# A change to a kernel

A Trainium2 kernel in Tile for eight cores. Each change is traced through the code before it is run; then its result is given, and at the end why.

## The inputs

From the reference program:

~~~python
kernel_name = 'mk_seq_preln_d1_jaxref_r8_45be99'
~~~

The reference program's inputs, by name, type and shape, before any split over the cores:

~~~text
L0_attn_x: bfloat16 [4, 512, 256]
L0_attn_Wq: bfloat16 [256, 2048]
L0_attn_Wk: bfloat16 [256, 512]
L0_attn_Wv: bfloat16 [256, 512]
L0_attn_Wo: bfloat16 [2048, 256]
L0_attn_gq: bfloat16 [128]
L0_attn_gk: bfloat16 [128]
L0_ffn_w_router: bfloat16 [8, 256]
L0_ffn_wg: bfloat16 [8, 640, 256]
L0_ffn_wu: bfloat16 [8, 640, 256]
L0_ffn_wd: bfloat16 [8, 256, 640]
L0_ffn_sg: bfloat16 [2, 640, 256]
L0_ffn_su: bfloat16 [2, 640, 256]
L0_ffn_sd: bfloat16 [2, 256, 640]
~~~

## The kernel

This version passes the check below.

~~~python
from concourse import bass, mybir
ACT = mybir.ActivationFunctionType
ALU = mybir.AluOpType
AX = mybir.AxisListType
BF = mybir.dt.bfloat16
FH = mybir.dt.float16
F32 = mybir.dt.float32
I32 = mybir.dt.int32
U32 = mybir.dt.uint32
REDO_AT = 4
NOSYNC = mybir.DependencyInfo(mybir.DependencyClass.NoSync, mybir.DependencyReason.DATA)
def input_shard_spec():
    return {"L0_attn_x": (("core_a", "core_b"), None, None)}
def kernel(tc, ins, outs):
    nc = tc.nc
    out = outs[0]
    x = ins["L0_attn_x"]
    Wq, Wk, Wv, Wo = (ins["L0_attn_" + n] for n in ("Wq", "Wk", "Wv", "Wo"))
    gq, gk = ins["L0_attn_gq"], ins["L0_attn_gk"]
    wr = ins["L0_ffn_w_router"]
    wg, wu, wd = ins["L0_ffn_wg"], ins["L0_ffn_wu"], ins["L0_ffn_wd"]
    sg, su, sd = ins["L0_ffn_sg"], ins["L0_ffn_su"], ins["L0_ffn_sd"]
    V, S, G, T = nc.vector, nc.scalar, nc.gpsimd, nc.tensor
    pid = nc.partition_id()
    par = pid % 2
    with tc.sbuf_pool(name="w", bufs=1) as wp, tc.sbuf_pool(name="aw", bufs=2) as aw, tc.psum_pool(name="ps", bufs=1) as ps:
        ap = wp
        S.preload_act_table_set("natural_log_exp_and_others")
        x_sb = ap.tile([128, 4, 256], BF, name="x_sb")
        xr = x[0].rearrange("(j p) h -> p j h", p=128)
        nc.sync.dma_start(out=x_sb[:, 0:2], in_=xr[:, 0:2])
        nc.sync.dma_start(out=x_sb[:, 2:4], in_=xr[:, 2:4])
        g_col = wp.tile([128, 2], BF, name="g_col")
        nc.gpsimd.dma_start(out=g_col[:, 0:1], in_=gq[:].rearrange("(p o) -> p o", o=1))
        nc.gpsimd.dma_start(out=g_col[:, 1:2], in_=gk[:].rearrange("(p o) -> p o", o=1))
        wk_sb = ap.tile([128, 2, 512], BF, name="wk_sb")
        wv_sb = ap.tile([128, 2, 512], BF, name="wv_sb")
        wq_sb = ap.tile([128, 2, 2048], BF, name="wq_sb", tag="t10")
        wo_sb = ap.tile([128, 16, 256], BF, name="wo_sb")
        nc.sync.dma_start(out=wk_sb[:], in_=Wk[:, :].rearrange("(k p) c -> p k c", p=128))
        wqr = Wq[:, :].rearrange("(k p) c -> p k c", p=128)
        for c in range(2):
            nc.sync.dma_start(out=wq_sb[:, :, c * 1024 : (c + 1) * 1024], in_=wqr[:, :, c * 1024 : (c + 1) * 1024])
        nc.sync.dma_start(out=wv_sb[:], in_=Wv[:, :].rearrange("(k p) c -> p k c", p=128))
        nc.sync.dma_start(out=wo_sb[:], in_=Wo[:, :].rearrange("(k p) c -> p k c", p=128))
        WgS = wp.tile([128, 2, 1280], BF, name="WgS")
        WuS = wp.tile([128, 2, 1280], BF, name="WuS")
        WdS = wp.tile([128, 5, 512], BF, name="WdS")
        Wg = wp.tile([128, 2, 5120], BF, name="Wg")
        Wu = wp.tile([128, 2, 5120], BF, name="Wu")
        Wd = wp.tile([128, 5, 2048], BF, name="Wd")
        def bank(nm, shape=(128, 512), dt=F32):
            return ps.tile(list(shape), dt, tag="S", bufs=3, name=nm)
        def obank(nm, shape=(128, 512), dt=F32):
            return ps.tile(list(shape), dt, tag="O", bufs=2, name=nm)
        def tbank(nm, shape=(128, 512), dt=FH):
            return ps.tile(list(shape), dt, tag="t", bufs=2, name=nm)
        wz = ap.tile([128, 512], BF, name="wz")
        V.memset(wz[:], 0.0)
        idh = wp.tile([128, 128], FH, name="idh")
        V.memset(idh[:], 0.0)
        G.affine_select(out=idh[:], in_=idh[:], pattern=[[-1, 128]], compare_op=ALU.not_equal, fill=1.0, base=0, channel_multiplier=1)
        eps5 = wp.tile([128, 1], F32, name="eps5")
        V.memset(eps5[:], 1e-5)
        eps6 = wp.tile([128, 1], F32, name="eps6")
        V.memset(eps6[:], 1e-6)
        eps6s = wp.tile([128, 1], F32, name="eps6s")
        V.memset(eps6s[:], 128e-6)
        vaug = ap.tile([128, 4, 4, 129], FH, name="vaug")
        V.memset(vaug[:, :, :, 128:129], 1.0)
        PTs = [[], []]
        for j in range(2):
            for b in range(2):
                pt = ap.tile([128, 4, 256 * (j + 1)], BF, name=f"pt{j}{b}", tag=f"pt{j}{b}")
                V.memset(pt[:, :, 256 * j + 128 : 256 * j + 192], 0.0)
                PTs[j].append(pt)
        ones_b = wp.tile([128, 128], BF, name="ones_b")
        V.memset(ones_b[:], 1.0)
        idf = wp.tile([128, 128], F32, name="idf")
        V.memset(idf[:], 0.0)
        warm = tbank("warm", dt=F32)
        for _ in range(9):
            T.matmul(warm[:], lhsT=wz[:, 0:128], rhs=wz[:], start=True, stop=True)
        og = wp.tile([128, 2], BF, name="og")
        V.memset(og[:, 0:1], 1.0)
        xhT = ap.tile([128, 2, 512], FH, name="xhT")
        xqT = ap.tile([128, 2, 256], FH, name="xqT")
        kT = ap.tile([128, 4, 512], FH, name="kT")
        sck = ap.tile([128, 16], F32, name="sck")
        qT = ap.tile([128, 16, 256], FH, name="qT", tag="t8")
        OT = ap.tile([128, 16, 256], FH, name="OT")
        x1 = wp.tile([128, 2, 256], F32, name="x1")
        def rsqrt(dst, src, eps, n):
            ln = S.activation(dst, src, ACT.Ln, bias=eps[:])
            S.activation(dst, dst, ACT.Exp, scale=-0.5)
            return ln
        st = ap.tile([128, 4, 6], F32, name="st")
        mv = ap.tile([128, 4, 2], F32, name="mv")
        rs = ap.tile([128, 4, 1], F32, name="rs")
        xh = ap.tile([128, 4, 256], FH, name="xh")
        for jj in range(2):
            for j in (2 * jj, 2 * jj + 1):
                V.bn_stats(st[:, j, :], x_sb[:, j, :])
                V.bn_aggr(mv[:, j, :], st[:, j, :])
            rsqrt(rs[:, 2 * jj : 2 * jj + 2, 0], mv[:, 2 * jj : 2 * jj + 2, 1], eps5, 2)
            for j in (2 * jj, 2 * jj + 1):
                V.tensor_scalar(xh[:, j, :], x_sb[:, j, :], mv[:, j, 0:1], rs[:, j, :], op0=ALU.subtract, op1=ALU.mult)
        for k in range(2):
            t = tbank("xt")
            for j in range(4):
                T.transpose(t[:, j * 128 : (j + 1) * 128], xh[:, j, k * 128 : (k + 1) * 128], idh[:])
            (S.copy if k else V.tensor_copy)(xhT[:, k, :], t[:])
        G.affine_select(out=idf[:], in_=idf[:], pattern=[[-1, 128]], compare_op=ALU.not_equal, fill=1.0, base=0, channel_multiplier=1)
        gg = wp.tile([128, 1], F32, name="gg")
        G.tensor_tensor(gg[:], g_col[:, 0:1], g_col[:, 1:2], op=ALU.mult)
        G.tensor_tensor(og[:, 1:2], gg[:], gg[:], op=ALU.mult)
        mask2 = wp.tile([128, 2, 64], BF, name="mask2")
        G.memset(mask2[:], 1.0)
        G.affine_select(out=mask2[:], in_=mask2[:], pattern=[[1, 2], [2, 64]], compare_op=ALU.is_ge, fill=0.0, base=0, channel_multiplier=-1)
        par2 = wp.tile([128, 2], F32, name="par2")
        G.memset(par2[:, 0:1], 0.0)
        G.memset(par2[:, 1:2], 1.0)
        V.tensor_copy(
            xqT[:].rearrange("p (k o) i -> p k o i", o=1),
            xhT[:].rearrange("p k (i two) -> p k two i", two=2)[:, :, bass.ds(par, 1), :],
        )
        ss = ps.tile([128, 16, 2], F32, tag="wo", bufs=1, name="ss")
        skr = ap.tile([128, 16], F32, name="skr")
        bnd = ap.tile([128, 16], F32, name="bnd")
        bad = ap.tile([128, 16], BF, name="bad")
        def proj_k(c):
            for kv in (2 * c, 2 * c + 1):
                kp = bank("kp")
                for k in range(2):
                    T.matmul(kp[:], lhsT=wk_sb[:, k, kv * 128 : (kv + 1) * 128], rhs=xhT[:, k, :], start=k == 0, stop=k == 1)
                ksq = aw.tile([128, 512], BF, name="ksq")
                S.activation(ksq[:], kp[:], ACT.Square)
                V.tensor_scalar(kT[:, kv, :], kp[:], gg[:], None, op0=ALU.mult)
                for kb in range(4):
                    T.matmul(ss[:, kv * 4 + kb, :], lhsT=ksq[:, kb * 128 : (kb + 1) * 128], rhs=og[:], start=True, stop=True)
            r = slice(8 * c, 8 * c + 8)
            rsqrt(skr[:, r], ss[:, r, 0], eps6s, 8)
            V.tensor_tensor(bnd[:, r], ss[:, r, 1], skr[:, r], op=ALU.mult)
            V.tensor_tensor(bnd[:, r], bnd[:, r], skr[:, r], op=ALU.mult)
            V.scalar_tensor_tensor(sck[:, r], bnd[:, r], 32.0, skr[:, r], op0=ALU.is_le, op1=ALU.mult)
            G.tensor_scalar(bad[:, r], bnd[:, r], 32.0, None, op0=ALU.is_gt)
        def proj_v(kb):
            vp = bank("vp")
            for k in range(2):
                T.matmul(vp[:], lhsT=xhT[:, k, kb * 128 : (kb + 1) * 128], rhs=wv_sb[:, k, :], start=k == 0, stop=k == 1)
            S.copy(vaug[:, kb, :, 0:128], vp[:].rearrange("p (kv d) -> p kv d", kv=4))
        def proj_q(j, g):
            qp = (obank if j == 0 and g < 2 else bank)("qp")
            for k in range(2):
                T.matmul(qp[:], lhsT=xqT[:, k, j * 128 : (j + 1) * 128], rhs=wq_sb[:, k, g * 512 : (g + 1) * 512], start=k == 0, stop=k == 1)
            qn = aw.tile([128, 4, 128], FH, name="qn")
            qs = aw.tile([128, 4, 1], F32, name="qs")
            junk = aw.tile([128, 128], BF, name="junk")
            for h in range(4):
                S.activation(junk[:], qp[:, h * 128 : (h + 1) * 128], ACT.Square, scale=128.0**-0.5, accum_out=qs[:, h, :])
            rsqrt(qs[:, :, 0], qs[:, :, 0], eps6, 4)
            V.tensor_tensor(qn[:], qp[:].rearrange("p (u d) -> p u d", d=128), qs[:].to_broadcast([128, 4, 128]), op=ALU.mult)
            t = tbank("qt")
            for h in range(4):
                T.transpose(t[:, h * 128 : (h + 1) * 128], qn[:, h, :], idh[:])
            V.tensor_copy(qT[:, 4 * g : 4 * g + 4, j * 128 : (j + 1) * 128], t[:].rearrange("p (h n) -> p h n", h=4))
        wo_ps = [None]
        wo_first = [None]
        def project_out(j, g, on):
            if wo_ps[0] is None:
                wo_ps[0] = ps.tile([128, 2, 256], F32, tag="wo", bufs=1, name="wo_ps")
            t = tbank("ot")
            for h in range(4):
                T.transpose(t[:, h * 128 : (h + 1) * 128], on[:, h, :], idh[:])
            V.tensor_copy(OT[:, 4 * g : 4 * g + 4, j * 128 : (j + 1) * 128], t[:].rearrange("p (h n) -> p h n", h=4))
            for h in range(4):
                m = T.matmul(wo_ps[0][:, j, :], lhsT=OT[:, 4 * g + h, j * 128 : (j + 1) * 128], rhs=wo_sb[:, 4 * g + h, :], start=wo_first[0] is None, stop=g == 3 and h == 3, skip_group_check=True)
                if wo_first[0] is None:
                    wo_first[0] = m
                else:
                    tc.add_manual_dep(m.ins, wo_first[0].ins.name, NOSYNC, reason="bank cleared first")
        def attention(j, g):
            PT = PTs[j][g % 2]
            for kb in range(2 * j + 2):
                half = kb == 2 * j + 1
                q0 = j * 128 + (64 if half else 0)
                n = 64 if half else 128
                off = kb * 128 + (64 if half else 0)
                sp = bank("sp")
                T.matmul(
                    sp[:, 0 : 4 * n].rearrange("p (h n) -> p h n", n=n),
                    lhsT=kT[:, g, kb * 128 : (kb + 1) * 128],
                    rhs=qT[:, 4 * g : 4 * g + 4, q0 : (j + 1) * 128],
                    start=True,
                    stop=True,
                )
                S.activation(PT[:, :, off : off + n], sp[:, 0 : 4 * n].rearrange("p (h n) -> p h n", n=n), ACT.Exp, scale=sck[:, g * 4 + kb : g * 4 + kb + 1])
                if kb >= 2 * j:
                    V.tensor_tensor(PT[:, :, off : off + 64], PT[:, :, off : off + 64], mask[:].rearrange("p (o i) -> p o i", o=1).to_broadcast([128, 4, 64]), op=ALU.mult)
            on = aw.tile([128, 4, 128], FH, name="on")
            for hp in range(2):
                op = obank("op", (128, 2, 129))
                for i in range(2):
                    for kb in range(2 * j + 2):
                        T.matmul(op[:, i, :], lhsT=PT[:, 2 * hp + i, kb * 128 : (kb + 1) * 128], rhs=vaug[:, kb, g, :], start=kb == 0, stop=kb == 2 * j + 1)
                rl = aw.tile([128, 2, 1], F32, name="rl")
                V.reciprocal(rl[:], op[:, :, 128:129])
                V.tensor_tensor(on[:, 2 * hp : 2 * hp + 2, :], op[:, :, 0:128], rl[:].to_broadcast([128, 2, 128]), op=ALU.mult)
            project_out(j, g, on)
        mask = wp.tile([128, 64], BF, name="mask")
        parc = wp.tile([128, 1], F32, name="parc")
        proj_k(0)
        proj_q(0, 0)
        G.tensor_copy(mask[:], mask2[:, bass.ds(par, 1), :].rearrange("p o i -> p (o i)"))
        G.tensor_copy(parc[:], par2[:, bass.ds(par, 1)])
        proj_v(0)
        proj_v(1)
        proj_q(0, 1)
        proj_k(1)
        idb = wp.tile([128, 128], BF, name="idb")
        G.tensor_copy(idb[:], idf[:])
        tri = wp.tile([128, 128], BF, name="tri")
        G.affine_select(out=tri[:], in_=ones_b[:], pattern=[[1, 128]], compare_op=ALU.is_gt, fill=0.0, base=0, channel_multiplier=-1)
        io8 = wp.tile([128, 8], U32, name="io8")
        G.iota(io8[:], pattern=[[1, 8]], base=0, channel_multiplier=0)
        io_i = wp.tile([128, 128], I32, name="io_i")
        G.iota(io_i[:], pattern=[[1, 128]], base=1, channel_multiplier=0)
        iota = wp.tile([128, 128], BF, name="iota")
        G.tensor_copy(iota[:], io_i[:])
        wr_sb = wp.tile([8, 256], BF, name="wr_sb")
        nc.gpsimd.dma_start(out=wr_sb[:], in_=wr[:, :])
        xo_sb = wp.tile([128, 2, 256], BF, name="xo_sb")
        nc.gpsimd.dma_start(
            out=xo_sb[:],
            in_=x[0].rearrange("(j p two) h -> two p j h", p=128, two=2)[bass.ds(par, 1)].rearrange("o p j h -> p (o j) h"),
        )
        nc.sync.dma_start_transpose(out=WgS[:], in_=sg[:, :, :].rearrange("e i h -> (e i) h"))
        nc.sync.dma_start_transpose(out=WuS[:], in_=su[:, :, :].rearrange("e i h -> (e i) h"))
        nc.sync.dma_start_transpose(out=WdS[:], in_=sd[:, :, :].rearrange("e h i -> (e h) i"))
        for e in range(0, 8, 2):
            nc.sync.dma_start_transpose(out=Wg[:, :, e * 640 : (e + 2) * 640], in_=wg[e : e + 2].rearrange("e i h -> (e i) h"))
            nc.sync.dma_start_transpose(out=Wu[:, :, e * 640 : (e + 2) * 640], in_=wu[e : e + 2].rearrange("e i h -> (e i) h"))
            nc.sync.dma_start_transpose(out=Wd[:, :, e * 256 : (e + 2) * 256], in_=wd[e : e + 2].rearrange("e h i -> (e h) i"))
        st2 = wp.tile([128, 2, 6], F32, name="st2")
        mv2 = wp.tile([128, 2, 2], F32, name="mv2")
        rs2 = wp.tile([128, 2, 1], F32, name="rs2")
        x2b = wp.tile([128, 2, 256], BF, name="x2b")
        x1T = wp.tile([128, 2, 256], F32, name="x1T")
        wsum = wp.tile([128, 8], F32, name="wsum")
        onf = wp.tile([128, 128], F32, name="onf")
        G.memset(onf[:], 1.0)
        x2Tb = wp.tile([128, 2, 256], BF, name="x2Tb")
        wrT = wp.tile([128, 2, 8], F32, name="wrT")
        neg = wp.tile([128, 2, 8], F32, name="neg")
        sc = wp.tile([128, 2, 8], F32, name="sc")
        top = wp.tile([128, 2, 8], F32, name="top")
        tix = wp.tile([128, 2, 8], U32, name="tix")
        hit = wp.tile([128, 2, 8, 2], F32, name="hit")
        mk = wp.tile([128, 2, 8], F32, name="mk")
        mkb = wp.tile([128, 2, 8], BF, name="mkb")
        den = wp.tile([128, 2, 1], F32, name="den")
        comb = wp.tile([128, 2, 8], BF, name="comb")
        combf = wp.tile([128, 2, 8], F32, name="combf")
        keep = wp.tile([128, 1], F32, name="keep")
        V.memset(keep[:], 1.0)
        pos = wp.tile([128, 2, 8], F32, name="pos")
        def router_weights():
            wrp = tbank("wrp", (128, 2, 8), BF)
            for k in range(2):
                T.transpose(wrp[:, k, :], wr_sb[:, k * 128 : (k + 1) * 128], idb[0:8, 0:8])
            V.tensor_copy(wrT[:], wrp[:])
            wsp = tbank("wsum_ps", (128, 8), F32)
            for k in range(2):
                T.matmul(wsp[:], lhsT=onf[:], rhs=wrT[:, k, :], start=k == 0, stop=k == 1)
            V.tensor_copy(wsum[:], wsp[:])
        def residual(j):
            V.tensor_tensor(x1[:, j, :], wo_ps[0][:, j, :], xo_sb[:, j, :], op=ALU.add)
        def norm2(j):
            tps = tbank("x1t", (128, 2, 128), F32)
            for k in range(2):
                T.transpose(tps[:, k, :], x1[:, j, k * 128 : (k + 1) * 128], idf[:])
            V.bn_stats(st2[:, j, :], x1[:, j, :])
            V.tensor_copy(x1T[:, :, j * 128 : (j + 1) * 128], tps[:])
            V.bn_aggr(mv2[:, j, :], st2[:, j, :])
            ln = rsqrt(rs2[:, j, :], mv2[:, j, 1:2], eps5, 1)
            V.tensor_scalar(x2b[:, j, :], x1[:, j, :], mv2[:, j, 0:1], rs2[:, j, :], op0=ALU.subtract, op1=ALU.mult)
            return ln
        def flip(j):
            tps = tbank("x2t", (128, 2, 128), BF)
            for k in range(2):
                T.transpose(tps[:, k, :], x2b[:, j, k * 128 : (k + 1) * 128], idb[:])
            S.copy(x2Tb[:, :, j * 128 : (j + 1) * 128], tps[:])
        def route(j):
            lg = tbank("lg", (128, 8), F32)
            for k in range(2):
                T.matmul(lg[:], lhsT=x1T[:, k, j * 128 : (j + 1) * 128], rhs=wrT[:, k, :], start=k == 0, stop=k == 1)
            V.scalar_tensor_tensor(neg[:, j, :], wsum[:], mv2[:, j, 0:1], lg[:], op0=ALU.mult, op1=ALU.subtract)
            V.tensor_scalar(neg[:, j, :], neg[:, j, :], rs2[:, j, :], 86.0, op0=ALU.mult, op1=ALU.min)
            ex = S.activation(sc[:, j, :], neg[:, j, :], ACT.Exp)
            V.tensor_scalar(sc[:, j, :], sc[:, j, :], 1.0, None, op0=ALU.add)
            V.reciprocal(sc[:, j, :], sc[:, j, :])
            V.max(top[:, j, :], sc[:, j, :])
            V.max_index(tix[:, j, :], top[:, j, :], sc[:, j, :])
            V.tensor_tensor(
                hit[:, j],
                tix[:, j, 0:2].rearrange("p (o i) -> p o i", o=1).to_broadcast([128, 8, 2]),
                io8[:].rearrange("p (e o) -> p e o", o=1).to_broadcast([128, 8, 2]),
                op=ALU.is_equal,
            )
            V.tensor_tensor(mkb[:, j, :], hit[:, j, :, 0], hit[:, j, :, 1], op=ALU.add)
            V.tensor_tensor(mk[:, j, :], hit[:, j, :, 0], hit[:, j, :, 1], op=ALU.add)
            pp = tbank("pp", (128, 8), F32)
            T.matmul(pp[:], lhsT=tri[:], rhs=mkb[:, j, :], start=True, stop=j == 0)
            if j:
                T.matmul(pp[:], lhsT=ones_b[:], rhs=mkb[:, 0, :], start=False, stop=True)
            V.scalar_tensor_tensor(pos[:, j, :], pp[:], 1.0, mk[:, j, :], op0=ALU.add, op1=ALU.mult)
            V.tensor_tensor(den[:, j, :], top[:, j, 0:1], top[:, j, 1:2], op=ALU.add)
            V.reciprocal(den[:, j, :], den[:, j, :])
            V.scalar_tensor_tensor(combf[:, j, :], sc[:, j, :], den[:, j, :], mk[:, j, :], op0=ALU.mult, op1=ALU.mult)
            V.tensor_copy(comb[:, j, :], combf[:, j, :])
            return ex
        attention(0, 0)
        proj_q(0, 2)
        attention(0, 1)
        proj_q(0, 3)
        proj_q(1, 0)
        attention(0, 2)
        proj_v(2)
        proj_q(1, 1)
        attention(0, 3)
        proj_v(3)
        proj_q(1, 2)
        router_weights()
        residual(0)
        norm2(0)
        flip(0)
        attention(1, 0)
        proj_q(1, 3)
        route(0)
        attention(1, 1)
        attention(1, 2)
        attention(1, 3)
        acc = ps.tile([128, 2, 256], F32, tag="wo", bufs=1, name="acc")
        first = [None]
        def accum(j, lhsT, rhs, stop=False):
            m = T.matmul(acc[:, j, :], lhsT=lhsT, rhs=rhs, start=first[0] is None, stop=stop, skip_group_check=True)
            if first[0] is None:
                first[0] = m
            else:
                tc.add_manual_dep(m.ins, first[0].ins.name, NOSYNC, reason="bank cleared first")
            return m
        silus = []
        def glu(dst, n, jobs):
            gp = bank("gp")
            up = obank("up")
            for i, (wgs, wus, rhs) in enumerate(jobs):
                for k in range(2):
                    T.matmul(gp[:, i * n : (i + 1) * n], lhsT=wgs[k], rhs=rhs[k], start=k == 0, stop=k == 1)
            for i, (wgs, wus, rhs) in enumerate(jobs):
                for k in range(2):
                    T.matmul(up[:, i * n : (i + 1) * n], lhsT=wus[k], rhs=rhs[k], start=k == 0, stop=k == 1)
            m = len(jobs) * n
            gs = aw.tile([128, 512], BF, name="gs", bufs=3)
            silus.append(S.activation(gs[:, 0:m], gp[:, 0:m], ACT.Silu))
            V.tensor_tensor(dst, gs[:, 0:m], up[:, 0:m], op=ALU.mult)
        aS = wp.tile([128, 2, 10, 128], BF, name="aS")
        def shared(j):
            for c in range(0, 10, 4):
                jobs = []
                its = range(c, min(c + 4, 10))
                for it in its:
                    sl = slice(it * 128, (it + 1) * 128)
                    jobs.append(([WgS[:, k, sl] for k in range(2)], [WuS[:, k, sl] for k in range(2)], [x2Tb[:, k, j * 128 : (j + 1) * 128] for k in range(2)]))
                glu(aS[:, j, c : its[-1] + 1, :].rearrange("p a b -> p (a b)"), 128, jobs)
            for it in range(10):
                e, i = divmod(it, 5)
                accum(j, aS[:, j, it, :], WdS[:, i, e * 256 : (e + 1) * 256])
        Gm = wp.tile([128, 2, 8, 128], BF, name="Gm", tag="pt11")
        ws = wp.tile([128, 8], F32, name="ws")
        GT = wp.tile([128, 8, 2, 128], BF, name="GT", tag="pt10")
        xe = [wp.tile([128, 1024], BF, name=f"xe{k}", tag=f"pt0{k}") for k in range(2)]
        aR = wp.tile([128, 40, 128], BF, name="aR", tag="t10")
        def select(j):
            for e in range(8):
                (G if e % 2 else V).tensor_scalar(Gm[:, j, e, :], iota[:], pos[:, j, e : e + 1], None, op0=ALU.is_equal)
        def after(later, earlier):
            tc.add_manual_dep(later.ins, earlier.ins.name, NOSYNC, reason="fewer table switches")
        with tc.high_priority():
            residual(1)
            ln1 = norm2(1)
            ex1 = route(1)
        silus.clear()
        shared(0)
        back_to_ln = S.preload_act_table_set("natural_log_exp_and_others")
        after(back_to_ln, silus[-1])
        after(ln1, back_to_ln)
        silus.clear()
        flip(1)
        shared(1)
        after(silus[0], ex1)
        select(0)
        with tc.high_priority():
            select(1)
        nbad = tbank("nbad", (128, 24), F32)
        T.matmul(nbad[:, 0:16], lhsT=ones_b[:], rhs=bad[:], start=True, stop=True)
        for j in range(2):
            T.matmul(nbad[:, 16:24], lhsT=ones_b[:], rhs=mkb[:, j, :], start=j == 0, stop=j == 1)
        many = wp.tile([128, 8], F32, name="many")
        nb1 = wp.tile([128, 2], F32, name="nb1")
        nbi = wp.tile([128, 1], I32, name="nbi")
        V.tensor_scalar(many[:], nbad[:, 16:24], 128.0, None, op0=ALU.is_gt)
        V.tensor_reduce(nb1[:, 0:1], nbad[:, 0:16], axis=AX.X, op=ALU.max)
        V.tensor_reduce(nb1[:, 1:2], many[:], axis=AX.X, op=ALU.max)
        V.tensor_tensor(nbi[:], nb1[:, 0:1], nb1[:, 1:2], op=ALU.add)
        for hf in range(2):
            for k in range(2):
                xp = tbank("xp", dt=F32)
                for j in range(2):
                    T.matmul(xp[:], lhsT=x2b[:, j, k * 128 : (k + 1) * 128], rhs=Gm[:, j, hf * 4 : hf * 4 + 4, :].rearrange("p e s -> p (e s)"), start=j == 0, stop=j == 1)
                (S.copy if k else V.tensor_copy)(xe[k][:, hf * 512 : (hf + 1) * 512], xp[:])
        def weights():
            wsp = tbank("wsp", (128, 8), F32)
            for e in range(8):
                for j in range(2):
                    T.matmul(wsp[:, e : e + 1], lhsT=Gm[:, j, e, :], rhs=comb[:, j, e : e + 1], start=j == 0, stop=j == 1)
            V.tensor_copy(ws[:], wsp[:])
        def back(hf):
            gtp = tbank("gtp", (128, 4, 2, 128), BF)
            for e in range(4):
                for j in range(2):
                    T.transpose(gtp[:, e, j, :], Gm[:, j, hf * 4 + e, :], idb[:])
            (S.copy if hf else V.tensor_copy)(GT[:, hf * 4 : hf * 4 + 4], gtp[:])
        def down(e):
            yp = tbank("yp", (128, 256), F32)
            for i in range(5):
                T.matmul(yp[:], lhsT=aR[:, e * 5 + i, :], rhs=Wd[:, i, e * 256 : (e + 1) * 256], start=i == 0, stop=i == 4)
            ysb = aw.tile([128, 256], BF, name="ysb")
            S.activation(ysb[:], yp[:], ACT.Copy, scale=ws[:, e : e + 1])
            for j in range(2):
                accum(j, GT[:, e, j, :], ysb[:], stop=e == 7)
        def redo_all():
            cb = aw.tile([128, 2, 512], F32, name="cb", bufs=1)
            dg = aw.tile([128, 4, 128], F32, name="dg", bufs=1)
            kr = aw.tile([128, 512], F32, name="kr", bufs=1)
            sr = aw.tile([128, 512], F32, name="sr", bufs=1)
            pr = aw.tile([128, 512], BF, name="pr", bufs=1)
            prT = aw.tile([128, 512], BF, name="prT", bufs=1)
            mx = aw.tile([128, 1], F32, name="mx", bufs=1)
            lx = aw.tile([128, 1], F32, name="lx", bufs=1)
            o1 = aw.tile([128, 128], FH, name="o1", bufs=1)
            oT = aw.tile([128, 128], FH, name="oT", bufs=1)
            V.memset(keep[:], 0.0)
            for j in range(2):
                G.iota(cb[:, j, :], pattern=[[1, 512]], base=-256 * j, channel_multiplier=-2, allow_small_or_imprecise_dtypes=True)
                V.tensor_scalar(cb[:, j, :], cb[:, j, :], parc[:], -1e30, op0=ALU.is_gt, op1=ALU.mult)
            V.tensor_copy(x1[:], xo_sb[:])
            with tc.For_i(0, 16) as i:
                g = i // 4
                sk4 = skr[:, bass.ds(g * 4, 4)]
                V.tensor_tensor(dg[:], idf[:].rearrange("p (o n) -> p o n", o=1).to_broadcast([128, 4, 128]), sk4.rearrange("p (b o) -> p b o", o=1).to_broadcast([128, 4, 128]), op=ALU.mult)
                krp = obank("krp")
                T.matmul(krp[:], lhsT=onf[:], rhs=dg[:].rearrange("p b n -> p (b n)"), start=True, stop=True)
                V.tensor_copy(kr[:], krp[:])
                for j in range(2):
                    s_ps = bank("s_ps")
                    T.matmul(s_ps[:], lhsT=qT[:, bass.ds(i, 1), j * 128 : (j + 1) * 128].rearrange("p o n -> p (o n)"), rhs=kT[:, bass.ds(g, 1), :].rearrange("p o n -> p (o n)"), start=True, stop=True)
                    V.tensor_tensor(sr[:], s_ps[:], kr[:], op=ALU.mult)
                    V.tensor_tensor(sr[:], sr[:], cb[:, j, :], op=ALU.add)
                    V.tensor_reduce(mx[:], sr[:], axis=AX.X, op=ALU.max)
                    V.tensor_scalar(mx[:], mx[:], -1.0, None, op0=ALU.mult)
                    S.activation(pr[:], sr[:], ACT.Exp, bias=mx[:], accum_out=lx[:])
                    V.reciprocal(lx[:], lx[:])
                    pt = tbank("pt", dt=BF)
                    for kb in range(4):
                        T.transpose(pt[:, kb * 128 : (kb + 1) * 128], pr[:, kb * 128 : (kb + 1) * 128], idb[:])
                    V.tensor_copy(prT[:], pt[:])
                    o = obank("o", (128, 128))
                    for kb in range(4):
                        T.matmul(o[:], lhsT=prT[:, kb * 128 : (kb + 1) * 128], rhs=vaug[:, kb, bass.ds(g, 1), 0:128].rearrange("p o d -> p (o d)"), start=kb == 0, stop=kb == 3)
                    V.tensor_scalar(o1[:], o[:], lx[:], None, op0=ALU.mult)
                    ot = tbank("ot", (128, 128))
                    T.transpose(ot[:], o1[:], idh[:])
                    S.copy(oT[:], ot[:])
                    wp_ = bank("wo1", (128, 256))
                    T.matmul(wp_[:], lhsT=oT[:], rhs=wo_sb[:, bass.ds(i, 1), :].rearrange("p o n -> p (o n)"), start=True, stop=True)
                    V.tensor_tensor(x1[:, j, :], x1[:, j, :], wp_[:], op=ALU.add)
            for j in range(2):
                norm2(j)
                flip(j)
                route(j)
            po = aw.tile([128, 2, 16], F32, name="po", bufs=1)
            for s in range(2):
                V.tensor_scalar(po[:, :, s * 8 : s * 8 + 8], pos[:], -128.0 * s, None, op0=ALU.add)
            a1 = aw.tile([128, 5, 256], BF, name="a1", bufs=1)
            g1 = aw.tile([128, 256], BF, name="g1", bufs=1)
            def half_glu(dst, wg_, wu_, rhs, n):
                gp = bank("gp1", (128, 256))
                up = obank("up1", (128, 256))
                for k in range(2):
                    T.matmul(gp[:, 0:n], lhsT=wg_(k), rhs=rhs(k), start=k == 0, stop=k == 1)
                for k in range(2):
                    T.matmul(up[:, 0:n], lhsT=wu_(k), rhs=rhs(k), start=k == 0, stop=k == 1)
                S.activation(g1[:, 0:n], gp[:, 0:n], ACT.Silu)
                V.tensor_tensor(dst, g1[:, 0:n], up[:, 0:n], op=ALU.mult)
            with tc.For_i(0, 10) as it:
                half_glu(a1[:, 0, :], lambda k: WgS[:, k, bass.ds(it * 128, 128)], lambda k: WuS[:, k, bass.ds(it * 128, 128)], lambda k: x2Tb[:, k, :], 256)
                for j in range(2):
                    y1 = tbank("y1", (128, 256), F32)
                    T.matmul(y1[:], lhsT=a1[:, 0, j * 128 : (j + 1) * 128], rhs=WdS[:, bass.ds(it % 5, 1), bass.ds(it // 5 * 256, 256)].rearrange("p o n -> p (o n)"), start=True, stop=True)
                    V.tensor_tensor(x1[:, j, :], x1[:, j, :], y1[:], op=ALU.add)
            oh = aw.tile([128, 2, 128], BF, name="oh", bufs=1)
            ohT = aw.tile([128, 2, 128], BF, name="ohT", bufs=1)
            xq = aw.tile([128, 2, 128], BF, name="xq", bufs=1)
            y2 = aw.tile([128, 256], BF, name="y2", bufs=1)
            with tc.For_i(0, 16) as u:
                e = u % 8
                for j in range(2):
                    V.tensor_scalar(oh[:, j, :], iota[:], po[:, j, bass.ds(u, 1)], None, op0=ALU.is_equal)
                xp = obank("xp1", (128, 2, 128))
                for k in range(2):
                    for j in range(2):
                        T.matmul(xp[:, k, :], lhsT=x2b[:, j, k * 128 : (k + 1) * 128], rhs=oh[:, j, :], start=j == 0, stop=j == 1)
                V.tensor_copy(xq[:], xp[:])
                yd = tbank("yd", (128, 256), F32)
                for it in range(5):
                    sl = bass.ds(e * 640 + it * 128, 128)
                    half_glu(a1[:, it, 0:128], lambda k: Wg[:, k, sl], lambda k: Wu[:, k, sl], lambda k: xq[:, k, :], 128)
                    T.matmul(yd[:], lhsT=a1[:, it, 0:128], rhs=Wd[:, it, bass.ds(e * 256, 256)], start=it == 0, stop=it == 4)
                S.copy(y2[:], yd[:])
                for j in range(2):
                    V.tensor_scalar(oh[:, j, :], oh[:, j, :], combf[:, j, bass.ds(e, 1)], None, op0=ALU.mult)
                ohp = tbank("ohp", (128, 2, 128), BF)
                for j in range(2):
                    T.transpose(ohp[:, j, :], oh[:, j, :], idb[:])
                V.tensor_copy(ohT[:], ohp[:])
                for j in range(2):
                    y1 = bank("y1", (128, 256))
                    T.matmul(y1[:], lhsT=ohT[:, j, :], rhs=y2[:], start=True, stop=True)
                    V.tensor_tensor(x1[:, j, :], x1[:, j, :], y1[:], op=ALU.add)
        done = 0
        for c in range(10):
            jobs = []
            for it in range(4 * c, 4 * c + 4):
                e = it // 5
                sl = slice(it * 128, (it + 1) * 128)
                jobs.append(([Wg[:, k, sl] for k in range(2)], [Wu[:, k, sl] for k in range(2)], [xe[k][:, e * 128 : (e + 1) * 128] for k in range(2)]))
            glu(aR[:, 4 * c : 4 * c + 4, :].rearrange("p a b -> p (a b)"), 128, jobs)
            if c in (0, 1):
                back(c)
            if c == 0:
                weights()
            while (done + 1) * 5 <= 4 * c + 4 - 4:
                down(done)
                done += 1
            if c == REDO_AT:
                redo = nc.values_load(nbi[0:1, 0:1], min_val=0, max_val=1024)
                with tc.If(redo != 0, preferred_fallthrough_block=False):
                    redo_all()
        while done < 8:
            down(done)
            done += 1
        ob = wp.tile([128, 2, 256], BF, name="ob")
        for j in range(2):
            V.scalar_tensor_tensor(ob[:, j, :], acc[:, j, :], keep[:], x1[:, j, :], op0=ALU.mult, op1=ALU.add)
        every = wp.tile([128, 8, 512], BF, name="every", tag="t8")
        with tc.collective(replica_groups=[list(range(8))], shared_outs=[every[:]], sems=1) as cc:
            (recv,) = cc.sems
            inc = cc.remote_dma_broadcast_einops(every[:], ob[:].rearrange("p a b -> p (a b)"), remote_sem=recv, repeat="R p f -> S p R f")
            cc.wait_inc(recv, inc, acquire=[every[:]])
        for r in range(8):
            b, two = divmod(r, 2)
            (nc.sync if r % 2 else nc.scalar).dma_start(
                out=out[b].rearrange("(j p two) h -> two p j h", p=128, two=2)[two],
                in_=every[:, r].rearrange("p (j h) -> p j h", j=2),
            )
~~~

## The check

Each version is built for the chip and then run in the instruction-level simulator with its race detector on. The run must end, and the outputs must be finite and agree with the reference within bounds. A version can fail by a data race, a semaphore race, a deadlock, NaN or inf, wrong values, a read of memory that it has not written, or a refusal by the build. The simulator fills memory that was never written with NaN and refuses most reads of bytes that still belong to an earlier tile. Tile gives a tile its slot at its first write; tiles of one tag take their slots in the order in which the code first writes them, while other ready work may be reordered; a deadlock over slots is found when the kernel is built.

## Change 1, to the kernel above

~~~diff
--- before.py
+++ after.py
@@ -350,15 +350,25 @@
                 tc.add_manual_dep(m.ins, first[0].ins.name, NOSYNC, reason="bank cleared first")
             return m
         silus = []
-        def glu(dst, n, jobs):
-            gp = bank("gp")
-            up = obank("up")
+        gpt = [bank(f"gpt{i}") for i in range(3)]
+        upt = [obank(f"upt{i}") for i in range(2)]
+        turn = [[0, 1, 2, 0, 2, 1] + [0, 1, 2] * 4, [0, 1] * 9]
+        def glu(dst, n, jobs, exs=None):
+            def mm(out_, k, ws_, rhs, i):
+                o = out_[:, i * n : (i + 1) * n]
+                if exs:
+                    m = T.matmul(filled(o, exs[i]), lhsT=ws_[k], rhs=filled(rhs[k], exs[i]), start=k == 0, stop=k == 1)
+                    after(m, sized)
+                else:
+                    T.matmul(o, lhsT=ws_[k], rhs=rhs[k], start=k == 0, stop=k == 1)
+            gp = gpt[turn[0].pop(0)]
+            up = upt[turn[1].pop(0)]
             for i, (wgs, wus, rhs) in enumerate(jobs):
                 for k in range(2):
-                    T.matmul(gp[:, i * n : (i + 1) * n], lhsT=wgs[k], rhs=rhs[k], start=k == 0, stop=k == 1)
+                    mm(gp, k, wgs, rhs, i)
             for i, (wgs, wus, rhs) in enumerate(jobs):
                 for k in range(2):
-                    T.matmul(up[:, i * n : (i + 1) * n], lhsT=wus[k], rhs=rhs[k], start=k == 0, stop=k == 1)
+                    mm(up, k, wus, rhs, i)
             m = len(jobs) * n
             gs = aw.tile([128, 512], BF, name="gs", bufs=3)
             silus.append(S.activation(gs[:, 0:m], gp[:, 0:m], ACT.Silu))
@@ -384,7 +394,7 @@
             for e in range(8):
                 (G if e % 2 else V).tensor_scalar(Gm[:, j, e, :], iota[:], pos[:, j, e : e + 1], None, op0=ALU.is_equal)
         def after(later, earlier):
-            tc.add_manual_dep(later.ins, earlier.ins.name, NOSYNC, reason="fewer table switches")
+            tc.add_manual_dep(later.ins, earlier.ins.name, NOSYNC, reason="order on one engine")
         with tc.high_priority():
             residual(1)
             ln1 = norm2(1)
@@ -399,24 +409,39 @@
         shared(1)
         after(silus[0], ex1)
         select(0)
+        ncl = wp.tile([128, 8], I32, name="ncl")
         with tc.high_priority():
+            cnt = tbank("cnt", (128, 8), F32)
+            for j in range(2):
+                T.matmul(cnt[:], lhsT=ones_b[:], rhs=mkb[:, j, :], start=j == 0, stop=j == 1)
+            V.tensor_scalar(ncl[:], cnt[:], 1.0, 128.0, op0=ALU.max, op1=ALU.min)
             select(1)
-        nbad = tbank("nbad", (128, 24), F32)
+            _, ns = nc.values_load_multi_w_load_instructions(
+                ncl[0:1, :], engines=[mybir.EngineType.PE], min_val=1, max_val=128,
+                skip_runtime_bounds_check_because="clamped to 1 .. 128 just above",
+            )
+            shapes = [T.shape_register(e) for e in range(8)]
+            T.move_shape(shapes[0:4], [[(1, n)] for n in ns[0:4]])
+            sized = T.move_shape(shapes[4:8], [[(1, n)] for n in ns[4:8]])
+        def filled(operand, e):
+            return operand.shape_from_register(shapes[e])
+        nbad = tbank("nbad", (128, 16), F32)
         T.matmul(nbad[:, 0:16], lhsT=ones_b[:], rhs=bad[:], start=True, stop=True)
-        for j in range(2):
-            T.matmul(nbad[:, 16:24], lhsT=ones_b[:], rhs=mkb[:, j, :], start=j == 0, stop=j == 1)
         many = wp.tile([128, 8], F32, name="many")
         nb1 = wp.tile([128, 2], F32, name="nb1")
         nbi = wp.tile([128, 1], I32, name="nbi")
-        V.tensor_scalar(many[:], nbad[:, 16:24], 128.0, None, op0=ALU.is_gt)
+        V.tensor_scalar(many[:], cnt[:], 128.0, None, op0=ALU.is_gt)
         V.tensor_reduce(nb1[:, 0:1], nbad[:, 0:16], axis=AX.X, op=ALU.max)
         V.tensor_reduce(nb1[:, 1:2], many[:], axis=AX.X, op=ALU.max)
         V.tensor_tensor(nbi[:], nb1[:, 0:1], nb1[:, 1:2], op=ALU.add)
         for hf in range(2):
             for k in range(2):
-                xp = tbank("xp", dt=F32)
-                for j in range(2):
-                    T.matmul(xp[:], lhsT=x2b[:, j, k * 128 : (k + 1) * 128], rhs=Gm[:, j, hf * 4 : hf * 4 + 4, :].rearrange("p e s -> p (e s)"), start=j == 0, stop=j == 1)
+                xp = (gpt if hf else upt)[k]
+                for i in range(4):
+                    e = hf * 4 + i
+                    for j in range(2):
+                        m = T.matmul(filled(xp[:, i * 128 : (i + 1) * 128], e), lhsT=x2b[:, j, k * 128 : (k + 1) * 128], rhs=filled(Gm[:, j, e, :], e), start=j == 0, stop=j == 1)
+                        after(m, sized)
                 (S.copy if k else V.tensor_copy)(xe[k][:, hf * 512 : (hf + 1) * 512], xp[:])
         def weights():
             wsp = tbank("wsp", (128, 8), F32)
@@ -458,11 +483,11 @@
                 g = i // 4
                 sk4 = skr[:, bass.ds(g * 4, 4)]
                 V.tensor_tensor(dg[:], idf[:].rearrange("p (o n) -> p o n", o=1).to_broadcast([128, 4, 128]), sk4.rearrange("p (b o) -> p b o", o=1).to_broadcast([128, 4, 128]), op=ALU.mult)
-                krp = obank("krp")
+                krp = upt[0]
                 T.matmul(krp[:], lhsT=onf[:], rhs=dg[:].rearrange("p b n -> p (b n)"), start=True, stop=True)
                 V.tensor_copy(kr[:], krp[:])
                 for j in range(2):
-                    s_ps = bank("s_ps")
+                    s_ps = gpt[j]
                     T.matmul(s_ps[:], lhsT=qT[:, bass.ds(i, 1), j * 128 : (j + 1) * 128].rearrange("p o n -> p (o n)"), rhs=kT[:, bass.ds(g, 1), :].rearrange("p o n -> p (o n)"), start=True, stop=True)
                     V.tensor_tensor(sr[:], s_ps[:], kr[:], op=ALU.mult)
                     V.tensor_tensor(sr[:], sr[:], cb[:, j, :], op=ALU.add)
@@ -474,16 +499,16 @@
                     for kb in range(4):
                         T.transpose(pt[:, kb * 128 : (kb + 1) * 128], pr[:, kb * 128 : (kb + 1) * 128], idb[:])
                     V.tensor_copy(prT[:], pt[:])
-                    o = obank("o", (128, 128))
+                    o = upt[j][:, 0:128]
                     for kb in range(4):
-                        T.matmul(o[:], lhsT=prT[:, kb * 128 : (kb + 1) * 128], rhs=vaug[:, kb, bass.ds(g, 1), 0:128].rearrange("p o d -> p (o d)"), start=kb == 0, stop=kb == 3)
-                    V.tensor_scalar(o1[:], o[:], lx[:], None, op0=ALU.mult)
+                        T.matmul(o, lhsT=prT[:, kb * 128 : (kb + 1) * 128], rhs=vaug[:, kb, bass.ds(g, 1), 0:128].rearrange("p o d -> p (o d)"), start=kb == 0, stop=kb == 3)
+                    V.tensor_scalar(o1[:], o, lx[:], None, op0=ALU.mult)
                     ot = tbank("ot", (128, 128))
                     T.transpose(ot[:], o1[:], idh[:])
                     S.copy(oT[:], ot[:])
-                    wp_ = bank("wo1", (128, 256))
-                    T.matmul(wp_[:], lhsT=oT[:], rhs=wo_sb[:, bass.ds(i, 1), :].rearrange("p o n -> p (o n)"), start=True, stop=True)
-                    V.tensor_tensor(x1[:, j, :], x1[:, j, :], wp_[:], op=ALU.add)
+                    wp_ = gpt[2][:, 0:256]
+                    T.matmul(wp_, lhsT=oT[:], rhs=wo_sb[:, bass.ds(i, 1), :].rearrange("p o n -> p (o n)"), start=True, stop=True)
+                    V.tensor_tensor(x1[:, j, :], x1[:, j, :], wp_, op=ALU.add)
             for j in range(2):
                 norm2(j)
                 flip(j)
@@ -494,8 +519,8 @@
             a1 = aw.tile([128, 5, 256], BF, name="a1", bufs=1)
             g1 = aw.tile([128, 256], BF, name="g1", bufs=1)
             def half_glu(dst, wg_, wu_, rhs, n):
-                gp = bank("gp1", (128, 256))
-                up = obank("up1", (128, 256))
+                gp = gpt[0]
+                up = upt[0]
                 for k in range(2):
                     T.matmul(gp[:, 0:n], lhsT=wg_(k), rhs=rhs(k), start=k == 0, stop=k == 1)
                 for k in range(2):
@@ -516,11 +541,11 @@
                 e = u % 8
                 for j in range(2):
                     V.tensor_scalar(oh[:, j, :], iota[:], po[:, j, bass.ds(u, 1)], None, op0=ALU.is_equal)
-                xp = obank("xp1", (128, 2, 128))
+                xp = upt[1][:, 0:256].rearrange("p (k n) -> p k n", k=2)
                 for k in range(2):
                     for j in range(2):
                         T.matmul(xp[:, k, :], lhsT=x2b[:, j, k * 128 : (k + 1) * 128], rhs=oh[:, j, :], start=j == 0, stop=j == 1)
-                V.tensor_copy(xq[:], xp[:])
+                V.tensor_copy(xq[:], xp)
                 yd = tbank("yd", (128, 256), F32)
                 for it in range(5):
                     sl = bass.ds(e * 640 + it * 128, 128)
@@ -534,9 +559,9 @@
                     T.transpose(ohp[:, j, :], oh[:, j, :], idb[:])
                 V.tensor_copy(ohT[:], ohp[:])
                 for j in range(2):
-                    y1 = bank("y1", (128, 256))
-                    T.matmul(y1[:], lhsT=ohT[:, j, :], rhs=y2[:], start=True, stop=True)
-                    V.tensor_tensor(x1[:, j, :], x1[:, j, :], y1[:], op=ALU.add)
+                    y1 = gpt[1 + j][:, 0:256]
+                    T.matmul(y1, lhsT=ohT[:, j, :], rhs=y2[:], start=True, stop=True)
+                    V.tensor_tensor(x1[:, j, :], x1[:, j, :], y1, op=ALU.add)
         done = 0
         for c in range(10):
             jobs = []
@@ -544,7 +569,7 @@
                 e = it // 5
                 sl = slice(it * 128, (it + 1) * 128)
                 jobs.append(([Wg[:, k, sl] for k in range(2)], [Wu[:, k, sl] for k in range(2)], [xe[k][:, e * 128 : (e + 1) * 128] for k in range(2)]))
-            glu(aR[:, 4 * c : 4 * c + 4, :].rearrange("p a b -> p (a b)"), 128, jobs)
+            glu(aR[:, 4 * c : 4 * c + 4, :].rearrange("p a b -> p (a b)"), 128, jobs, [it // 5 for it in range(4 * c, 4 * c + 4)])
             if c in (0, 1):
                 back(c)
             if c == 0:
~~~

### Trace

1. Hunks in order.
 - glu: three fixed tiles `gpt` (tag "S", bufs=3) and two `upt` (tag "O", bufs=2) replace fresh tiles. `turn` picks among them, and an optional `exs` gives register-sized matmuls ordered after `sized`.
 - after(): only the reason text changes.
 - New SBUF tile `ncl`, 32 bytes per partition; PSUM tile `cnt` (tag "t"); PE register loads and eight shape registers; `nbad` shrinks to 16 columns; `many` reads `cnt`.
 - xp moves from tag "t" to `upt` and `gpt`, with one matmul pair per expert.
 - redo_all: every bank/obank becomes a slice of `gpt` or `upt`.
 - Main loop: glu gets the expert list.

2. Slots. Could a fourth "S" tile or a third "O" tile still be requested while the fixed ones live? After `gpt` the remaining code calls norm2, flip, route, weights, back and down, all on tbank. In redo_all the calls krp, s_ps, o, wo1, gp1, up1, xp1 and the last y1 are all rewritten; y1 of the 10-trip loop, yd, pt, ot and ohp were and stay tbank. So "S" holds exactly 3 and "O" exactly 2. First writes go gpt0, gpt1, gpt2 in shared(0) and upt0, upt1, the creation order. Earlier sp, qp and op tiles release through their readers, so no slot cycle appears.

3. Turns. Shared has c = 0, 4, 8, so 3 calls per j, 6 in all; the main loop has 10, total 16. `turn[0]` has 6 + 12 = 18 entries and `turn[1]` 18, so no pop fails. gp order: 0,1,2 | 0,2,1 | 0,1,2,0,1,2,0,1,2,0. up order alternates 0,1.

4. Are all 512 columns of every fixed tile written before a full read? shared(0): c=0 fills gpt0/upt0, c=4 fills gpt1/upt1, c=8 has two jobs, so gpt2 gets columns 0:256 only and the Silu reads 0:256. shared(1): c=0 on gpt0, c=4 on gpt2 with four jobs, which fills it, c=8 on gpt1 columns 0:256. So before any register-sized write, all five tiles are fully written. The second six-entry pattern swaps 1 and 2 for exactly this purpose. Overlapping writes keep their order because they are the same tile's columns. Closed.

5. Stale columns in xp. For hf=0, upt[k] receives n_e columns of each 128-column block and the copy reads all 512; columns past n_e hold old shared up values, finite. In hf=1 they hold old gate sums. The PSUM page of the Trainium skill says a `first_mm` matmul clears bits, not data, and that unwritten bytes stay readable. So `xe` holds finite leftovers past n_e.

6. Do the leftovers reach the output? The routed glu reads rhs through `filled(rhs[k], exs[i])`, n_e columns, and writes n_e columns. Silu reads all 512, so aR has finite leftovers at slots past n_e. In down, yp row s depends only on slot s; rows past n_e are finite and are multiplied by `ws[:, e]`. ws for an unused slot sums Gm column times comb, and that Gm column is all zero, so ysb is 0 there. GT rows for that slot are zero as well. Zero times finite is zero. Magnitudes are one activation deep, so no overflow is in sight.

7. Is n_e the right bound? pos is (rank + 1) for a hit, else 0; iota runs 1..128. Slot columns 0..count-1 are therefore used. cnt sums mkb over 128 partitions and both j, the count, clamped to 1..128. Count 0 gives n=1, and column 0 is then a zero Gm column: fine. Count 200 gives 128, and `many` > 128 triggers redo as before. The first, middle and last main calls: c=0 items 0..3 give experts 0,0,0,0; c=4 items 16..19 give 3,3,3,3; c=9 items 36..39 give 7. c=1 items 4..7 give 0,1,1,1, each item with its own register and xe block of the same expert.

8. Accumulation bits. In the xp loop each expert starts a group in a bank that other experts share. Could the start of i=1 land between j=0 and j=1 of i=0? Code order puts j=0 and j=1 of one i adjacent. These matmuls all write one bank of one tile, and there PE work keeps code order. The tensor-engine page of the Trainium skill says matmuls complete in program order. No fault. In glu, k=0 and k=1 have the same inputs ready, so they stay together.

9. `sized`. Does a matmul see its shape register loaded? Each register-sized matmul has a NoSync edge after the second move_shape, and both moves are on the tensor engine's queue, the first move earlier in code and equally ready. `ncl` is written by V and loaded by PE from SBUF, a tracked tile read. The loads depend on cnt, which depends on mkb[:,1], computed in route(1); nothing there waits for a later PE instruction, so no cycle. The details of the register calls are not printed.

10. cnt in tag "t". It is held until `many` reads it. The other slot goes to nbad, whose reader needs only `bad`. flip(1)'s tile is written earlier in code and freed by its S.copy. `many` depends on cnt alone. With xp off tag "t", wsp and gtp follow after these release. No deadlock. V writes I32 into SBUF; one PSUM input per V instruction holds.

11. xe hf=0 copies read upt0 and upt1, hf=1 copies gpt0 and gpt1; c=0 then writes gpt0 and upt0, which conflicts with the reads of the same tile, so it is ordered after them. Engine pairs in one bank are serialized within a tensor. No collision.

12. Redo branch. krp in upt0 is copied to kr before o (j=0) writes upt0; s_ps is gpt[j], wp_ is gpt2, all read by V before the next write. The u loop: xp in upt1 is copied to xq, half_glu uses gpt0/upt0, y1 uses gpt1 and gpt2. Writes 0:256 suit the reads. Afterwards c=5..9 find finite leftovers.

13. Names: `after`, `shapes`, `sized` and `filled` are used inside glu only with exs set, after all are defined. The xp loop follows them too. Legal.

14. Weighing. The riskiest new access is the full 512-column read of `gpt` and `upt` after short writes; it is closed by the `[0, 1, 2, 0, 2, 1]` turn, which has filled all five tiles. What stays open is the register-shape interface; it shows no fault on the printed lines. The forecast is a pass.

Verdict before the run: it passes the check (chance of passing: 77 in 100).

### Result

The version passed the check.

## Why change 1 passed

A near version read memory that it had not written, or went out of bounds:

~~~text
concourse.bass_interp.WorkerFailure: Worker process crashed during simulation: 1 (exit code 1), 2 (exit code 1), 3 (exit code 1), 4 (exit code 1), 5 (exit code 1), 6 (exit code 1), 7 (exit code 1), 8 (exit code 1)
Worker 1 raised RuntimeError: Attempt to read data for psum tensor xp_1119 (id: 104) accessed memory that's potentially conflicting with
- warm_159 (line 57, id: 1)
- ot_872 (line 57, id: 83)
- x2t_987 (line 57, 
~~~

From that version to this one (the hunks that bear on the fault; 5 others are left out):

~~~diff
--- before.py
+++ after.py
@@ -351,4 +351,7 @@
             return m
         silus = []
+        gpt = [bank(f"gpt{i}") for i in range(3)]
+        upt = [obank(f"upt{i}") for i in range(2)]
+        turn = [[0, 1, 2, 0, 2, 1] + [0, 1, 2] * 4, [0, 1] * 9]
         def glu(dst, n, jobs, exs=None):
             def mm(out_, k, ws_, rhs, i):
@@ -359,6 +362,6 @@
                 else:
                     T.matmul(o, lhsT=ws_[k], rhs=rhs[k], start=k == 0, stop=k == 1)
-            gp = bank("gp")
-            up = obank("up")
+            gp = gpt[turn[0].pop(0)]
+            up = upt[turn[1].pop(0)]
             for i, (wgs, wus, rhs) in enumerate(jobs):
                 for k in range(2):
@@ -434,5 +437,5 @@
         for hf in range(2):
             for k in range(2):
-                xp = tbank("xp", dt=F32)
+                xp = (gpt if hf else upt)[k]
                 for i in range(4):
                     e = hf * 4 + i
~~~

The easiest place to break is the full-width read after a short write. `filled(xp[:, i * 128 : (i + 1) * 128], e)` writes only the loaded count of columns in each 128-column block, yet the copy into `xe[k]` reads `xp[:]`, all 512. The near version took `xp` fresh with `tbank("xp", dt=F32)`. The columns past each count were then bytes of that slot's earlier tiles, and the message names `xp` with `warm`, `ot` and `x2t`, all of tag "t". The deciding rule is the check's: most reads of bytes that still belong to an earlier tile are refused.

Here `xp = (gpt if hf else upt)[k]` reuses a tile whose 512 columns `shared` already wrote. `gpt[0]` and `gpt[1]` are filled in `shared(0)`. `gpt[2]` gets 256 columns there and is filled in `shared(1)`, because the first six turns end 0, 2, 1. `upt` alternates, so both are filled in `shared(0)`.

The routed `glu` has the same shape, a Silu over `gp[:, 0:m]` after short writes. With `bank("gp")` it would likely be refused too (not run).

The leftovers are finite, and they meet zero columns of `Gm`: `ws` is zero for those slots and the `GT` rows are zero.

On a chip. No chip run of this version is shown, and a pass in the simulator leaves that open.

The trace in hindsight. The forecast was right. Step 4 decided it, with steps 5 and 6: every fixed tile is full before a short write, and the leftovers are multiplied by zero.

Three descriptions are false. Step 4 says "The second six-entry pattern swaps 1 and 2"; there is one six-entry list, and its last three entries, 0, 2, 1, serve `shared(1)`. Step 14 says that turn "has filled all five tiles"; it covers the three `gpt` tiles, and `[0, 1] * 9` covers the two `upt` tiles. Step 8 says that in `glu` "k=0 and k=1 have the same inputs ready"; in the routed calls k=0 reads `xe[0]`, copied by `V.tensor_copy`, and k=1 reads `xe[1]`, copied by `S.copy`, so the two need not be ready together.

Step 8 rested, in `glu`, on a guess about which operands are ready. Step 9 rested on unprinted register and shape calls. The result settles, for the simulated schedule only, that neither gave wrong values.

To carry over. When matmuls into a PSUM tile become register-sized but a later copy or activation still reads the full width, check that each tile, under that same name, had every column written earlier, following the turn list through the short last call. Then check that the leftover columns meet zeros downstream.
